# A change to a kernel

A Trainium2 kernel in raw Bass. Each change is traced through the code before it is run; then its result is given, and at the end why.

## The inputs

The reference program's inputs, by name, type and shape:

~~~text
L0_attn_hidden_states: float32 [16, 256, 128]
L0_attn_Wq: float32 [128, 128]
L0_attn_Wk: float32 [128, 128]
L0_attn_Wv: float32 [128, 128]
L0_attn_conv_q: float32 [128, 4]
L0_attn_conv_k: float32 [128, 4]
L0_attn_conv_v: float32 [128, 4]
L0_attn_Wb: float32 [4, 128]
L0_attn_Wmix: float32 [4, 128]
L0_attn_norm_w: float32 [32]
L0_attn_Wo: float32 [128, 128]
L0_ffn_Wq: float32 [128, 128]
L0_ffn_bq: float32 [128]
L0_ffn_Wk: float32 [128, 128]
L0_ffn_bk: float32 [128]
L0_ffn_Wv: float32 [128, 128]
L0_ffn_bv: float32 [128]
L0_ffn_Wo: float32 [128, 128]
L0_ffn_bo: float32 [128]
L0_ffn_gW: float32 [128, 8]
L0_ffn_gb: float32 [8]
L0_ffn_W1: float32 [8, 128, 256]
L0_ffn_b1: float32 [8, 256]
L0_ffn_W2: float32 [8, 256, 128]
L0_ffn_b2: float32 [8, 128]
L0_ffn_ln1_g: float32 [128]
L0_ffn_ln1_b: float32 [128]
L0_ffn_ln2_g: float32 [128]
L0_ffn_ln2_b: float32 [128]
L1_attn_w_in: float32 [128, 512]
L1_attn_conv_w: float32 [256, 1, 4]
L1_attn_conv_b: float32 [256]
L1_attn_w_B: float32 [256, 16]
L1_attn_w_C: float32 [16, 256]
L1_attn_w_out: float32 [256, 128]
L1_ffn_Wg: float32 [8, 128]
L1_ffn_W1: float32 [8, 256, 128]
L1_ffn_W2: float32 [8, 128, 256]
L1_ffn_W3: float32 [8, 256, 128]
L2_attn_w1: float32 [128, 128]
L2_attn_w2: float32 [128, 128]
L2_attn_v: float32 [128, 1]
L2_ffn_centroids: float32 [8, 128]
L2_ffn_ln_g: float32 [128]
L2_ffn_ln_b: float32 [128]
L2_ffn_w1: float32 [8, 128, 512]
L2_ffn_b1: float32 [8, 512]
L2_ffn_w2: float32 [8, 512, 128]
L2_ffn_b2: float32 [8, 128]
L3_attn_pos_embed: float32 [4, 256, 128]
L3_attn_W_Q: float32 [16, 128, 64]
L3_attn_b_Q: float32 [16, 64]
L3_attn_W_K: float32 [16, 128, 64]
L3_attn_b_K: float32 [16, 64]
L3_attn_W_V: float32 [16, 128, 64]
L3_attn_b_V: float32 [16, 64]
L3_attn_W_O: float32 [16, 64, 128]
L3_attn_b_O: float32 [128]
L3_ffn_gate_w: float32 [6, 128]
L3_ffn_gate_b: float32 [6]
L3_ffn_ew1: float32 [6, 128, 128]
L3_ffn_ew2: float32 [6, 128, 128]
L3_ffn_ew3: float32 [6, 128, 128]
L3_ffn_fc1: float32 [128, 128]
L3_ffn_fc2: float32 [128, 128]
L3_ffn_fc3: float32 [128, 128]
~~~

## The kernel

This version passes the check below. Parts that the changes do not touch are left out, as marked.

~~~python
from contextlib import ExitStack, contextmanager
import concourse.bass as bass
import numpy as np
from concourse import mybir
F32 = mybir.dt.float32
BF16 = mybir.dt.bfloat16
I32 = mybir.dt.int32
ALU = mybir.AluOpType
ACT = mybir.ActivationFunctionType
AX = mybir.AxisListType
P = 128
D = 128
BATCH = 16
SEQ = 256
TOK = BATCH * SEQ
BLK = TOK // P
GB = 4
GT = GB * P
GRP = TOK // GT
# ... lines 20 to 24 left out
        step = ctx.enter_context(nc.Fori(0, steps)) if steps > 1 else 0
# ... lines 26 to 35 left out
class Chain:
    def __init__(self, engine, sem):
        self.engine, self.sem, self.count = engine, sem, 0
    def __call__(self, instruction):
        self.count += 1
        instruction.then_inc(self.sem, 1)
        self.engine.wait_ge(self.sem, self.count)
class Memory:
    def __init__(self, nc, ctx):
        self.nc, self.ctx = nc, ctx
    def sb(self, name, shape, dt=F32):
        return self.ctx.enter_context(self.nc.sbuf_tensor(name, shape, dt))
    def psum(self, name, shape, dt=F32):
        return self.ctx.enter_context(self.nc.psum_tensor(name, shape, dt))
def opening(nc, c, m, h, pairs):
    with phase(nc, ["filled", "cut", "zero", "same", "clear", "loaded_sp", "loaded_act"]) as (block, _, sems):
        filled, cut, zero, same, clear, loaded_sp, loaded_act = sems
# ... lines 53 to 102 left out
WINDOW = 16
# ... lines 104 to 107 left out
        self.ident = mem.sb("ident", [P, P])
        self.ones = mem.sb("ones", [P, P])
        self.triu = mem.sb("triu", [P, P])
# ... lines 111 to 117 left out
        self.xnt = mem.sb("xn_ch", [P, TOK])
# ... lines 119 to 125 left out
        mem = Memory(nc, ctx)
        self.c, self.src, self.dst, self.dst_ch, self.gain, self.shift = c, src, dst, dst_ch, gain, shift
        self.combined, self.router, self.ready, self.banks = combined, router, ready, banks
        self.gate = mem.sb(name + "_gate", [P, 3, GB, D]) if combined else None
# ... lines 130 to 132 left out
        self.bias = mem.sb(name + "_bias", [P, GRP, GB])
# ... lines 134 to 180 left out
        y, spread = self.out(g), [P, GB, D]
# ... lines 182 to 263 left out
WAYS = 16
EXPONENT = 0x7F800000
GONE = 1e30
def experts(nc, c, st, name, src_ch, w_tok, n_exp, chunks, func, w1, w2, b1=None, w3=None, b2=None, residual=None, ready=(), spent=(),
            closing=None, late=(), out=None, fetch=(), fetched=None):
# ... lines 269 to 274 left out
        mem = Memory(nc, ctx)
# ... lines 276 to 281 left out
        py = [mem.psum(f"{name}_py{k}", [P, GB, D]) for k in range(2)]
# ... lines 283 to 470 left out
def top_two(nc, c, st, name, logits, gate_b, n_exp, w_tok, softmax, ready=()):
    with ExitStack() as ctx:
        mem = Memory(nc, ctx)
# ... lines 474 to 477 left out
        wide = [P, BLK, n_exp]
# ... lines 479 to 522 left out
CHUNK = 32
HEADS = 4
HD = 32
CPB = P // CHUNK
MATS = BLK * HEADS * CPB
NSEQ = GT // SEQ
class DeltaState:
    def __init__(self, nc, mem, st):
        self.same = mem.sb("gd_m_same", [P, P])
# ... lines 532 to 544 left out
    TAPS = 4
# ... lines 546 to 552 left out
        mem = Memory(nc, ctx)
# ... lines 554 to 559 left out
        gate = mem.sb("gp_gate", [P, CH * SG, 2 * HEADS])
# ... lines 561 to 690 left out
def recur(nc, c, st, m, w_o, norm_w, inv, eps, fetch, fetched):
    with ExitStack() as ctx:
        mem = Memory(nc, ctx)
# ... lines 694 to 701 left out
        state = mem.sb("gr_state", [P, CPB, SG, P])
# ... lines 703 to 706 left out
        py = mem.psum("gr_py", [P, SG, P])
# ... lines 708 to 714 left out
        with phase(nc, names) as (block, _, sems):
# ... lines 716 to 838 left out
            def _(act):
# ... lines 840 to 854 left out
                def save_back(t):
                    act.wait_ge(back_ready, t + 1)
                    act.activation(by_seq[:, :, t, :], py[:, :, :].rearrange("p g (j i) -> p (g j) i", i=CHUNK), ACT.Copy,
                                   scale=norm_w[:, 0:1]).then_inc(back_saved, 1)
# ... lines 859 to 877 left out
            def _(dve):
                link = Chain(dve, dve_step)
                spread = [P, SG, P]
                by_head = lambda t: t.rearrange("p g (h x) -> p g h x", h=HEADS)
                wide = [P, SG, HEADS, HD]
# ... lines 883 to 904 left out
                def scale(t):
# ... lines 906 to 926 left out
            def _(pool):
                by_head = lambda t: t.rearrange("p g (h x) -> p g h x", h=HEADS)
                wide = [P, SG, HEADS, HD]
# ... lines 930 to 945 left out
        with phase(nc, names) as (block, _, (out_ready, out_saved_act, out_saved_dve)):
# ... lines 947 to 955 left out
            def _(act):
                for n in range(0, 8, 2):
                    act.wait_ge(out_ready, n + 1)
                    act.activation(st.s[:, 4 * n:4 * n + 4, :], banks[n][:, :, :], ACT.Copy).then_inc(out_saved_act, 1)
# ... lines 960 to 966 left out
        heads, hd, row = 16, 8, 32
# ... lines 968 to 979 left out
        hd, row = 8, 32
# ... lines 981 to 988 left out
def layers01(nc, c, st, a, landed):
    E, F = 8, 256
    U = E * F // P
    with ExitStack() as ctx:
        mem = Memory(nc, ctx)
# ... lines 994 to 1000 left out
        heads_fetched, ffn_fetched, x_fetched = (ctx.enter_context(nc.semaphore("l0_" + n))
                                                 for n in ("heads_fetched", "ffn_fetched", "x_fetched"))
        with ExitStack() as inner:
            mem = Memory(nc, inner)
            w3 = mem.sb("l0_w_qkv", [P, 3, P])
            taps = mem.sb("l0_taps", [P, 3, 4 * P])
# ... lines 1007 to 1026 left out
            ffn = [(gw[:, :], a["L0_ffn_gW"]), (gb[:, :], a["L0_ffn_gb"]), (norms[:, 0, :], a["L0_ffn_ln1_g"]),
# ... lines 1028 to 1030 left out
        INNER, STATES, TAPS = 256, 16, 4
        PARTS = INNER // P
        E1, H1 = 8, 256
        mem = Memory(nc, ctx)
        next_gw = mem.sb("l1f_gw", [P, E1])
# ... lines 1036 to 1048 stand in the diff
            mem = Memory(nc, inner)
            w_tok = mem.sb("l0f_w_tok", [P, BLK, E])
# ... lines 1051 to 1062 left out
        mem = Memory(nc, ctx)
# ... lines 1064 to 1066 left out
        ffn = [(w1[:, :, :], a["L1_ffn_W1"]), (w3[:, :, :], a["L1_ffn_W3"]), (w2[:, :, :], a["L1_ffn_W2"])]
        sent = nc.dram_tensor("l1x_sent", (TOK, D), F32, kind="Internal").ap()
# ... lines 1069 to 1075 stand in the diff
    HEADS, HD, ROW = 16, 8, 32
    QUADS = HEADS // 4
# ... lines 1078 to 1107 left out
    with ExitStack() as ctx:
        mem = Memory(nc, ctx)
# ... lines 1110 to 1125 left out
        with phase(nc, names, spent=[fetched]) as (block, _, sems):
# ... lines 1127 to 1142 left out
            def _(pool):
# ... lines 1144 to 1149 left out
                wide = [P, CPB, CHUNK, CHUNK]
# ... lines 1151 to 1165 left out
            def _(pe):
# ... lines 1167 to 1202 left out
                def turn(n):
# ... lines 1204 to 1249 left out
            def _(act):
                act.wait_ge(fetched, count)
                def save_q(n):
# ... lines 1253 to 1256 left out
                    act.activation(q[:, (n // QUADS) % 2, s, :], px[:, 0, :], ACT.Identity, bias=bq[:, s:s + 1]).then_inc(q_saved, 1)
                def exp(n):
# ... lines 1259 to 1262 left out
                    act.activation(prob[:, (n // 2) % 2, pair, :, :].rearrange("p g t s -> p g (t s)"),
                                   pst[:, :, :, :].rearrange("p g t s -> p g (t s)"), ACT.Exp, scale=SCALE).then_inc(exp_ready, 1)
                def save_z(n):
                    act.wait_ge(pz_ready, z_turn["pv", n] + 1)
                    act.activation(z[:, n % 2, :], pz[:, 0, :], ACT.Copy).then_inc(pz_free, 1)
# ... lines 1268 to 1271 left out
                def save_flip(b):
                    act.wait_ge(pz_ready, z_turn["flip", b] + 1)
                    act.activation(zt[:, :], pz[:, 0, :], ACT.Identity, bias=bv[:, 0:1]).then_inc(pz_free, 1)
# ... lines 1275 to 1289 left out
            def _(dve):
# ... lines 1291 to 1298 left out
                def highest(m):
                    n = m // 2
                    dve.wait_ge(scores_ready, m + 1)
                    if n >= 2:
                        dve.wait_ge(px_ready, x_turn["turn", n - 2] + 1)
                    to = peak[:, n % 2, :, 2 * (m % 2):2 * (m % 2) + 2, HD].rearrange("p t g -> p g t")
                    dve.tensor_reduce(to, ps[m % 2][:, :, :, :], AX.X, ALU.max, negate=True).then_inc(max_ready, 1)
                def add_peak(n):
                    dve.wait_ge(px_ready, x_turn["turn", n] + 1)
# ... lines 1308 to 1324 left out
                for m in range(STEPS):
# ... lines 1326 to 1335 left out
                    for what, n in jobs(m):
                        if what == "turn":
                            add_peak(n)
                        if what == "out":
                            add_out(n)
# ... lines 1341 to 1368 stand in the diff
        base = mem.sb("l1c_base", [P, E, T])
        thr = mem.sb("l1c_thr", [P, E, T])
        reached = mem.sb("l1c_reached", [P, E, T, BLK])
        part = mem.sb("l1c_part", [P, E, T])
        over = mem.sb("l1c_over", [P, E, T])
        kept = mem.sb("l1c_kept", [P, E])
# ... lines 1375 to 1393 stand in the diff
            def _(sp):
                for to, what in fetch:
                    sp.dma_start(to, what).then_inc(fetched, 16)
                sp.dma_start(sent.rearrange("(b p) d -> p b d", p=P), st.xn[:, :, :]).then_inc(kept_in_dram, 16)
                sp.dma_start(made.rearrange("(b p) d -> p b d", p=P), c.zero[:, 0:1, 0:D].to_broadcast([P, BLK, D])).then_inc(kept_in_dram, 16)
                sp.wait_ge(kept_in_dram, 32)
# ... lines 1400 to 1445 stand in the diff
                        pe.wait_ge(o_saved, g)
                    for j in range(GB):
                        for n in range(CH):
# ... lines 1449 to 1457 stand in the diff
                    pe.matmul(p_count[:, 0:E], c.ones[:, :], part[:, :, 0], start=True, stop=True)
                    pe.wait_ge(tie_ready, 1)
                    pe.matmul(p_before, c.ones[:, :], seen[:, :, :], start=True, stop=False)
                    pe.matmul(p_before, behind[:, :], tie[:, :, :], start=False, stop=True).then_inc(before_ready, 1)
                def first_places():
                    pe.wait_ge(lane_ready, 1)
                    pe.matmul(p_count[:, 0:E], c.triu[:, :], kept[:, :], start=True, stop=True).then_inc(first_ready, 1)
# ... lines 1465 to 1579 stand in the diff
                    if n + 1 < ROUNDS:
# ... lines 1581 to 1586 stand in the diff
                    if n + 1 < ROUNDS:
                        dve.scalar_tensor_tensor(thr[:, :, :], kept[:, :].unsqueeze(2).to_broadcast(rows), width[:, n:n + 1], base[:, :, :],
                                                 ALU.mult, ALU.add)
                    step(dve.scalar_tensor_tensor(low[:, :], kept[:, :], width[:, n:n + 1], low[:, :], ALU.mult, ALU.add))
                def find_ties():
                    step(dve.tensor_tensor(tie[:, :, :], score[:, :, :], low[:, :].unsqueeze(2).to_broadcast(spread), ALU.is_ge))
                    step(dve.tensor_scalar(low[:, :], low[:, :], width[:, ROUNDS - 1:ROUNDS], None, ALU.add))
# ... lines 1594 to 1600 stand in the diff
                    room = reached[:, :, 0, :]
                    dve.wait_ge(before_ready, 1)
                    step(dve.tensor_scalar(need[:, :], p_count[:, 0:E], -1.0, float(COUNT), ALU.mult, ALU.add))
                    step(dve.tensor_tensor(room, p_before, need[:, :].unsqueeze(2).to_broadcast(spread), ALU.is_lt))
                    step(dve.tensor_tensor(room, room, tie[:, :, :], ALU.mult))
                    step(dve.tensor_tensor(chosen[:, :, :], chosen[:, :, :], room, ALU.add))
# ... lines 1607 to 1618 stand in the diff
                    step(dve.tensor_scalar(seen[:, :, :], seen[:, :, :], -1.0, None, ALU.add))
                    step(dve.tensor_scalar(r.high[:, :, :], seen[:, :, :], float(P), None, ALU.is_ge))
                    for n in range(2, GB):
# ... lines 1622 to 1669 stand in the diff
        self.quarter = mem.sb("l1x_quarter", [P, GB])
# ... lines 1671 to 1673 left out
        self.piece = mem.sb("l1x_piece", [P, n_exp, BLK, 3], BF16)
def gathered_experts(nc, c, st, r, sent, made, E, chunks, w1, w3, w2, ready, landed, spent):
    V = 5
    with ExitStack() as ctx:
        mem = Memory(nc, ctx)
# ... lines 1679 to 1684 left out
        rows = mem.sb("l1x_rows", [P, E, GB, D])
# ... lines 1686 to 1693 left out
        py = mem.psum("l1x_py", [P, GB, D])
# ... lines 1695 to 1697 left out
        with phase(nc, gathers + names, spent=spent) as (block, _, sems):
# ... lines 1699 to 1728 left out
            def _(pe):
# ... lines 1730 to 1737 left out
                def turn(e):
# ... lines 1739 to 1783 left out
            def _(dve):
                dve.wait_ge(*ready)
                link = Chain(dve, dve_step)
                def build(e):
                    if e >= 2:
                        dve.wait_ge(listed, e - 1)
                    wide = [P, BLK, GB]
# ... lines 1791 to 1810 left out
                def gate(u):
                    e, f = u // chunks, u % chunks
                    dve.wait_ge(act_ready, u + 1)
                    dve.wait_ge(h3_ready, u + 1)
                    if f == 0 and e >= 2:
                        dve.wait_ge(y_ready, e - 1)
                    dve.tensor_tensor(hidden[:, e % 2, f, :], ph3[u % 2][:, :], act_out[:, u % 2, :], ALU.mult).then_inc(hidden_ready, 1)
# ... lines 1818 to 1842 left out
def layer2_mix_and_choose(nc, c, st, band, w1, w2, v, ready, scores, chosen, slot, src_tok, sent, n_exp, count, spent):
# ... lines 1844 to 1849 left out
    PER = 8
    LEAD = 2
    TURNS = n_exp - 1
    ROUNDS = PER - 2
    T = WAYS - 1
    with ExitStack() as ctx:
        mem = Memory(nc, ctx)
        v_place = mem.sb("l2_v_place", [P, CHUNKS, WIDE])
        pick = mem.sb("l2_pick", [P, CHUNKS, KG])
        padded = mem.sb("l2_padded", [P, 2, WINDOW - 1 + SEQ])
        q = mem.sb("l2_q", [P, 2, SEQ])
        th = mem.sb("l2_tanh", [P, 2, WINDOW, SEQ])
        score = mem.sb("l2_score", [P, 2, SEQ])
# ... lines 1863 to 1871 left out
        biggest = mem.sb("l2c_biggest", [P, 1])
        bound = mem.sb("l2c_bound", [P, 1])
        index = mem.sb("l2c_index", [P, T])
        width = mem.sb("l2c_width", [P, ROUNDS])
        offsets = mem.sb("l2c_offsets", [P, ROUNDS, T])
        low = mem.sb("l2c_low", [P, 1])
        base = mem.sb("l2c_base", [P, T])
        thr = mem.sb("l2c_thr", [P, T])
        reached = mem.sb("l2c_reached", [P, T, BLK])
# ... lines 1881 to 1884 left out
        before = mem.sb("l2c_before", [P, BLK + 1])
        one = mem.sb("l2c_one", [P, n_exp * BLK])
        need = mem.sb("l2c_need", [P, 1])
# ... lines 1888 to 1891 left out
        p_count = mem.psum("l2c_count", [P, 4 * P])
# ... lines 1893 to 1925 left out
                def project(b):
                    if b >= 2:
                        pe.wait_ge(pq_saved, 2 * (b - 1))
                    x = st.xnt[:, b * SEQ:(b + 1) * SEQ]
                    pe.matmul(pp[b % 2][:, 0, :], w2[:, :], x, start=True, stop=True)
                    pe.matmul(pp[b % 2][:, 1, :], w1[:, :], x, start=True, stop=True).then_inc(proj_ready, 1)
# ... lines 1932 to 1963 left out
                def count_over(m, n):
                    e, s = divmod(CHUNKS * (m - LEAD) + n, PER)
                    if not 0 <= e < TURNS:
                        return
                    if s < ROUNDS:
                        pe.wait_ge(part_ready, (ROUNDS + 1) * e + s + 1)
                        pe.matmul(p_count[:, 0:T], c.ones[:, :], part[:, :], start=True, stop=True).then_inc(count_ready, 1)
                    elif s == ROUNDS:
                        pe.wait_ge(part_ready, (ROUNDS + 1) * (e + 1))
                        pe.matmul(p_count[:, 0:1], c.ones[:, :], part[:, 0:1], start=True, stop=True).then_inc(count_ready, 1)
                        pe.wait_ge(tie_ready, e + 1)
                        pe.matmul(p_before, c.ones[:, :], before[:, 0:BLK], start=True, stop=False)
                        pe.matmul(p_before, c.triu[:, :], tie[:, :], start=False, stop=True).then_inc(before_ready, 1)
# ... lines 1977 to 2021 left out
                def save_out(b):
                    act.wait_ge(out_ready, b + 1)
                    act.activation(st.s[:, 2 * b:2 * b + 2, :], po[:, :, :], ACT.Copy).then_inc(out_saved, 1)
# ... lines 2025 to 2078 left out
                def shift(g):
                    dve.wait_ge(score_turned, SET * (g + 1))
                    link(dve.tensor_reduce(small[:, :], pw[:, :, :], AX.X, ALU.max))
                    dve.tensor_tensor(prob[:, 2 * SET * g:2 * SET * (g + 1), :], pw[:, :, :],
                                      small[:, :].unsqueeze(2).to_broadcast([P, 2 * SET, WINDOW]), ALU.subtract).then_inc(shifted, 1)
                def share(g):
                    some = prob[:, 2 * SET * g:2 * SET * (g + 1), :]
                    dve.wait_ge(exp_ready, g + 1)
                    link(dve.tensor_reduce(small[:, :], some, AX.X, ALU.add))
                    link(dve.reciprocal(small[:, :], small[:, :]))
                    dve.tensor_tensor(some, some, small[:, :].unsqueeze(2).to_broadcast([P, 2 * SET, WINDOW]), ALU.mult)\
                       .then_inc(weight_ready, 1)
# ... lines 2091 to 2135 left out
                def count_back(e, s):
                    if s < ROUNDS:
                        dve.wait_ge(count_ready, (ROUNDS + 1) * e + s + 1)
                        step(dve.tensor_scalar(over[:, :], p_count[:, 0:T], count - 0.5, None, ALU.is_ge, ALU.add, accum_out=kept[:, :]))
                        if s + 1 < ROUNDS:
                            dve.scalar_tensor_tensor(thr[:, :], kept[:, 0:1].to_broadcast([P, T]), width[:, s:s + 1], base[:, :],
                                                     ALU.mult, ALU.add)
                        step(dve.scalar_tensor_tensor(low[:, :], kept[:, :], width[:, s:s + 1], low[:, :], ALU.mult, ALU.add))
# ... lines 2144 to 2186 left out
def layers23(nc, c, st, a, out, landed):
    E, F = 8, 512
# ... lines 2189 to 2191 left out
    with ExitStack() as ctx:
        mem = Memory(nc, ctx)
# ... lines 2194 to 2198 left out
        fetched, ffn_fetched = (ctx.enter_context(nc.semaphore("l2_" + n)) for n in ("fetched", "ffn_fetched"))
# ... lines 2200 to 2224 left out
        NEXT, HEADS, HD = 6, 16, 64
        PAIRS = HEADS // 2
        mem = Memory(nc, ctx)
# ... lines 2228 to 2231 left out
        next_fetched, next_ffn_fetched = (ctx.enter_context(nc.semaphore("l3_" + n)) for n in ("fetched", "ffn_fetched"))
# ... lines 2233 to 2253 left out
        mem = Memory(nc, ctx)
# ... lines 2255 to 2258 left out
def layer3_attention(nc, c, st, w, ready, fetch, fetched, spent):
    HEADS, HD = 16, 64
# ... lines 2261 to 2267 left out
        for what, n, at in PLAN:
# ... lines 2269 to 2275 left out
        mem = Memory(nc, ctx)
# ... lines 2277 to 2418 left out
                def save_z(g):
                    b, n = g // PAIRS, g % PAIRS
                    act.wait_ge(z_ready, g + 1)
                    if b >= 2 and n == 0:
                        act.wait_ge(job_ready, turn_of["out", b - 2, 0] + 1)
                    act.activation(z[:, b % 2, n, :], pz[:, 0:SEQ], ACT.Identity, bias=bv[:, n:n + 1]).then_inc(z_saved, 1)
# ... lines 2425 to 2491 left out
        mem = Memory(nc, ctx)
        made = nc.dram_tensor("l2x_made", (TOK, D), F32, kind="Internal").ap()
        rows = mem.sb("l2x_rows", [P, BLK, D])
# ... lines 2495 to 2500 left out
        py = [inner.enter_context(nc.psum_tensor(f"l2x_py{n}", [P, GB, D], F32)) for n in range(2)]
# ... lines 2502 to 2630 left out
CH = SEQ // CHUNK
SG = BATCH // CPB
def gated_stack(nc, a, out):
    with ExitStack() as ctx:
        mem = Memory(nc, ctx)
        c, st = Constants(mem), State(mem)
# ... lines 2637 to 2642 left out
def rows(b, n=128):
# ... lines 2644 to 2714 left out
    for name, array in layout({k: np.asarray(v) for k, v in inputs.items()}).items():
        array = np.ascontiguousarray(array)
# ... lines 2717 to 2722 left out
~~~

## The check

Each version is built for the chip and then run in the instruction-level simulator with its race detector on. The run must end, and the outputs must be finite and agree with the reference within bounds. A version can fail by a data race, a semaphore race, a deadlock, NaN or inf, wrong values, a read of memory that it has not written, or a refusal by the build. The simulator fills memory that was never written with NaN and refuses most reads of bytes that still belong to an earlier tile.

## Change 1, to the kernel above

~~~diff
--- before.py
+++ after.py
@@ -1036,13 +1036,16 @@
         score = mem.sb("l1f_score", [P, E1, BLK])
         next_fetched, next_ffn_fetched = (ctx.enter_context(nc.semaphore("l1_" + n)) for n in ("fetched", "ffn_fetched"))
         w_in = mem.sb("l1_w_in", [P, 2 * PARTS, P])
-        conv_w = mem.sb("l1_conv_w", [P, PARTS, TAPS])
+        taps = mem.sb("l1_taps", [P, P, PARTS, TAPS])
         conv_b = mem.sb("l1_conv_b", [P, PARTS])
-        w_b = mem.sb("l1_w_b", [P, PARTS, STATES])
-        w_c = mem.sb("l1_w_c", [STATES, PARTS, P])
+        w_b = mem.sb("l1_w_b", [P, PARTS, 2 * STATES])
+        w_c = mem.sb("l1_w_c", [3 * STATES, PARTS, P])
         w_out = mem.sb("l1_w_out", [P, PARTS, D])
-        next_fetch = [(next_gw[:, :], a["L1_ffn_Wg"]), (w_in[:, :, :], a["L1_attn_w_in"]), (conv_w[:, :, :], a["L1_attn_conv_w"]),
-                      (conv_b[:, :], a["L1_attn_conv_b"]), (w_b[:, :, :], a["L1_attn_w_B"]), (w_c[:, :, :], a["L1_attn_w_C"]),
+        next_fetch = [(next_gw[:, :], a["L1_ffn_Wg"]), (w_in[:, :, :], a["L1_attn_w_in"]),
+                      (taps[:, :, :, :].rearrange("p c n k -> p (c n k)"),
+                       a["L1_attn_conv_w"].rearrange("c n k -> (c n k)").unsqueeze(0).to_broadcast([P, INNER * TAPS])),
+                      (conv_b[:, :], a["L1_attn_conv_b"]), (w_b[:, :, 0:STATES], a["L1_attn_w_B"]),
+                      (w_c[0:STATES, :, :], a["L1_attn_w_C"]), (w_c[2 * STATES:, :, :], a["L1_attn_w_C"]),
                       (w_out[:, :, :], a["L1_attn_w_out"])]
         next_ready = (next_fetched, 16 * len(next_fetch))
         with ExitStack() as inner:
@@ -1069,7 +1072,7 @@
         made = nc.dram_tensor("l1x_made", (TOK, D), F32, kind="Internal").ap()
         r = Routes(mem, E1)
         chosen = mem.sb("l1f_chosen", [P, E1, BLK])
-        layer1_mix_and_choose(nc, c, st, (w_in, conv_w, conv_b, w_b, w_c, w_out), next_ready, ffn, next_ffn_fetched, [next_fetched],
+        layer1_mix_and_choose(nc, c, st, (w_in, taps, conv_b, w_b, w_c, w_out), next_ready, ffn, next_ffn_fetched, [next_fetched],
                               score, chosen, r, sent, made)
         gathered_experts(nc, c, st, r, sent, made, E1, H1 // P, w1, w3, w2, (next_ffn_fetched, 16 * len(ffn)), landed, [next_ffn_fetched])
 def attention16(nc, c, st, m, h, inv, eps, at, fetched, count):
@@ -1341,28 +1344,35 @@
 def layer1_mix_and_choose(nc, c, st, w, ready, fetch, fetched, spent, score, chosen, r, sent, made):
     INNER, STATES, TAPS = 256, 16, 4
     CH = INNER // P
-    PAD = TAPS - 1
     NSEQ = GT // SEQ
+    ROWS = 32
     E, T, ROUNDS = 8, 3, 12
     COUNT = TOK // E
     with ExitStack() as ctx:
         mem = Memory(nc, ctx)
-        w_in, conv_w, conv_b, w_b, w_c, w_out = w
-        padded = mem.sb("l1_padded", [P, 2, CH, NSEQ, PAD + SEQ])
-        conv = mem.sb("l1_conv", [P, 2, CH, NSEQ, SEQ])
-        zs = mem.sb("l1_zs", [P, 3, CH, GT])
-        decay = mem.sb("l1_decay", [STATES, SEQ])
-        drive = mem.sb("l1_drive", [STATES, 2, NSEQ, SEQ])
-        state = mem.sb("l1_state", [STATES, 2, NSEQ, SEQ])
+        w_in, taps, conv_b, w_b, w_c, w_out = w
+        w_x = mem.sb("l1_w_x", [P, CH, TAPS, P])
+        xc = mem.sb("l1_xc", [P, 2, CH, NSEQ, SEQ])
+        zs = mem.sb("l1_zs", [P, 2, CH, GT])
+        decay = mem.sb("l1_decay", [NSEQ * ROWS, SEQ])
+        drive = mem.sb("l1_drive", [NSEQ * ROWS, 2, SEQ])
+        state = mem.sb("l1_state", [NSEQ * ROWS, 2, SEQ])
         yz = mem.sb("l1_yz", [P, 2, CH, GT])
-        p_in = [mem.psum(f"l1_p_in{n}", [P, NSEQ, SEQ]) for n in range(2 * CH)]
-        p_b = mem.psum("l1_p_b", [STATES, NSEQ, SEQ])
-        p_y = mem.psum("l1_p_y", [P, GT])
+        p_x = [mem.psum(f"l1_p_x{n}", [P, NSEQ, SEQ]) for n in range(CH)]
+        p_z = mem.psum("l1_p_z", [P, GT])
+        p_b = mem.psum("l1_p_b", [NSEQ * ROWS, SEQ])
+        p_y = [mem.psum(f"l1_p_y{n}", [P, NSEQ, SEQ]) for n in range(CH)]
         p_count = mem.psum("l1c_count", [P, 4 * P])
         p_before = p_count[:, 2 * P:2 * P + E * BLK].rearrange("p (e b) -> p e b", e=E)
-        biggest = mem.sb("l1c_biggest", [P, 1])
-        bound = mem.sb("l1c_bound", [P, 1])
+        p_o = mem.psum("l1_p_o", [P, GB, D])
+        own = mem.sb("l1c_own", [P, E + 1])
+        top = mem.sb("l1c_top", [E + 1, 1])
+        diagonal = mem.sb("l1c_diagonal", [E + 1, E + 1])
+        tops = mem.sb("l1c_tops", [P, E + 1])
+        bound = tops[:, E:E + 1]
+        expo = mem.sb("l1s_expo", [P, E, BLK])
         index = mem.sb("l1c_index", [P, T])
+        unit = mem.sb("l1c_unit", [P, ROUNDS])
         width = mem.sb("l1c_width", [P, ROUNDS])
         offsets = mem.sb("l1c_offsets", [P, ROUNDS, T])
         low = mem.sb("l1c_low", [P, E])
@@ -1375,19 +1385,16 @@
         tie = mem.sb("l1c_tie", [P, E, BLK])
         seen = mem.sb("l1c_seen", [P, E, BLK])
         need = mem.sb("l1c_need", [P, E])
-        best = mem.sb("l1s_best", [P, E])
-        top = mem.sb("l1s_top", [P, E])
         fresh = mem.sb("l1s_fresh", [P, E, BLK])
         behind = mem.sb("l1s_behind", [P, P])
-        p_o = mem.psum("l1_p_o", [P, GB, D])
-        names = ["l1_" + n for n in ("set", "in_ready", "x_saved", "tap_ready", "z_saved", "dve_step", "conv_ready", "xc_ready",
+        names = ["l1_" + n for n in ("set", "taps_ready", "x_ready", "z_ready", "z_saved", "xc_ready",
                                      "b_ready", "drive_ready", "state_ready", "y_ready", "yz_ready", "o_ready", "o_saved", "row_set",
-                                     "biggest_ready", "bound_ready", "best_ready", "top_ready", "choose_step", "part_ready", "count_ready",
+                                     "own_ready", "own_turned", "diagonal_ready", "tops_ready", "choose_step", "part_ready", "count_ready",
                                      "tie_ready", "before_ready", "shifted", "exp_ready", "lane_ready", "first_ready", "share_ready",
                                      "sum_ready", "kept_in_dram")]
         with phase(nc, names, spent=spent) as (block, _, sems):
-            (set_, in_ready, x_saved, tap_ready, z_saved, dve_step, conv_ready, xc_ready, b_ready, drive_ready, state_ready,
-             y_ready, yz_ready, o_ready, o_saved, row_set, biggest_ready, bound_ready, best_ready, top_ready, choose_step, part_ready,
+            (set_, taps_ready, x_ready, z_ready, z_saved, xc_ready, b_ready, drive_ready, state_ready,
+             y_ready, yz_ready, o_ready, o_saved, row_set, own_ready, own_turned, diagonal_ready, tops_ready, choose_step, part_ready,
              count_ready, tie_ready, before_ready, shifted, exp_ready, lane_ready, first_ready, share_ready, sum_ready,
              kept_in_dram) = sems
             @block.sync
@@ -1400,46 +1407,59 @@
             @block.gpsimd
             def _(pool):
                 exact = dict(channel_multiplier=0, allow_small_or_imprecise_dtypes=True)
-                pool.memset(padded[:, :, :, :, :], 0.0).then_inc(set_, 1)
+                pool.wait_ge(*ready)
+                pool.memset(w_b[:, :, STATES:], 0.0).then_inc(taps_ready, 1)
+                for n in range(CH):
+                    pool.tensor_tensor(w_x[:, n, :, :], taps[:, :, n, :].rearrange("p c k -> p k c"), w_in[:, n, :].unsqueeze(1).to_broadcast([P, TAPS, P]), ALU.mult)\
+                        .then_inc(taps_ready, 1)
+                pool.iota(index[:, :], pattern=[[1, T]], base=1, **exact).then_inc(set_, 1)
+                for n in range(ROUNDS):
+                    pool.memset(unit[:, n:n + 1], 4.0 / (T + 1) ** (n + 1)).then_inc(set_, 1)
                 pool.memset(decay[:, :], 0.9).then_inc(set_, 1)
-                pool.iota(index[:, :], pattern=[[1, T]], base=1, **exact).then_inc(row_set, 1)
-                pool.wait_ge(biggest_ready, 1)
-                pool.partition_all_reduce(bound[:, :], biggest[:, :], P, bass.bass_isa.ReduceOp.max).then_inc(bound_ready, 1)
-                pool.wait_ge(best_ready, 1)
-                pool.partition_all_reduce(top[:, :], best[:, :], P, bass.bass_isa.ReduceOp.max).then_inc(top_ready, 1)
                 pool.memset(fresh[:, :, :], 1.0).then_inc(row_set, 1)
                 pool.iota(r.column[:, :], pattern=[[1, P]], base=0, **exact).then_inc(row_set, 1)
                 pool.iota(r.quarter[:, :], pattern=[[1, GB]], base=0, **exact).then_inc(row_set, 1)
                 pool.iota(r.number[:, :, 0], pattern=[[1, BLK]], base=0, **exact).then_inc(row_set, 1)
                 pool.iota(r.number[:, :, 1], pattern=[[0, BLK]], base=0, channel_multiplier=1, allow_small_or_imprecise_dtypes=True)\
                     .then_inc(row_set, 1)
-                pool.wait_ge(row_set, 6)
+                pool.wait_ge(row_set, 5)
                 pool.memset(fresh[:, :, 0:1], 0.0).then_inc(row_set, 1)
             @block.tensor
             def _(pe):
                 pe.wait_ge(*ready)
-                def project(g):
-                    for n in range(2 * CH):
-                        if g >= 1:
-                            if n < CH:
-                                pe.wait_ge(tap_ready, CH * (g - 1) + n + 1)
-                            else:
-                                pe.wait_ge(z_saved, CH * (g - 1) + n - CH + 1)
-                        pe.matmul(p_in[n][:, :, :], w_in[:, n, :], st.xnt[:, g * GT:(g + 1) * GT], start=True, stop=True)\
-                          .then_inc(in_ready, 1)
+                x_at = st.xnt[:, :].rearrange("p (s l) -> p s l", s=BATCH)
+                def convolve(g, n):
+                    if g == 0:
+                        pe.wait_ge(taps_ready, n + 2)
+                    else:
+                        pe.wait_ge(xc_ready, CH * (g - 1) + n + 1)
+                    for lag in range(TAPS):
+                        ins = pe.matmul(p_x[n][:, :, lag:], w_x[:, n, TAPS - 1 - lag, :],
+                                        x_at[:, g * NSEQ:(g + 1) * NSEQ, 0:SEQ - lag], start=(lag == 0), stop=(lag == TAPS - 1),
+                                        skip_group_check=True)
+                    ins.then_inc(x_ready, 1)
+                def project(g, n):
+                    if CH * g + n >= 1:
+                        pe.wait_ge(z_saved, CH * g + n)
+                    pe.matmul(p_z[:, :], w_in[:, CH + n, :], st.xnt[:, g * GT:(g + 1) * GT], start=True, stop=True).then_inc(z_ready, 1)
                 def drive_in(g):
                     if g >= 1:
                         pe.wait_ge(drive_ready, g)
                     for n in range(CH):
                         pe.wait_ge(xc_ready, CH * g + n + 1)
-                        ins = pe.matmul(p_b[:, :, :], w_b[:, n, :], conv[:, g % 2, n, :, :], start=(n == 0), stop=(n == CH - 1))
+                        for s in range(NSEQ):
+                            ins = pe.matmul(p_b[s * ROWS:(s + 1) * ROWS, :], w_b[:, n, :], xc[:, g % 2, n, s, :],
+                                            start=(n == 0), stop=(n == CH - 1), skip_group_check=True)
                     ins.then_inc(b_ready, 1)
-                def read_out(g, n):
-                    if n == 0:
-                        pe.wait_ge(state_ready, NSEQ * (g + 1))
-                    if CH * g + n >= 1:
-                        pe.wait_ge(yz_ready, CH * g + n)
-                    pe.matmul(p_y[:, :], w_c[:, n, :], state[:, g % 2, :, :], start=True, stop=True).then_inc(y_ready, 1)
+                def read_out(g):
+                    pe.wait_ge(state_ready, g + 1)
+                    if g >= 1:
+                        pe.wait_ge(yz_ready, CH * g)
+                    for turn in range(CH):
+                        for s in range(NSEQ):
+                            n, seq = (s + turn) % CH, slice(s * ROWS, s * ROWS + STATES)
+                            ins = pe.matmul(p_y[n][:, s, :], w_c[seq, n, :], state[seq, g % 2, :], start=True, stop=True)
+                    ins.then_inc(y_ready, 1)
                 def mix_out(g):
                     pe.wait_ge(yz_ready, CH * (g + 1))
                     if g >= 1:
@@ -1449,9 +1469,15 @@
                             ins = pe.matmul(p_o[:, j, :], yz[:, g % 2, n, j * P:(j + 1) * P], w_out[:, n, :],
                                             start=(n == 0), stop=(n == CH - 1))
                     ins.then_inc(o_ready, 1)
-                def count_over(r):
-                    if r < ROUNDS:
-                        pe.wait_ge(part_ready, r + 1)
+                def turn_own():
+                    pe.wait_ge(own_ready, 1)
+                    pe.transpose(p_count[0:E + 1, 0:P], own[:, :], c.ident[:, :]).then_inc(own_turned, 1)
+                def spread_tops():
+                    pe.wait_ge(diagonal_ready, 1)
+                    pe.matmul(p_count[:, P:P + E + 1], c.ones[0:E + 1, :], diagonal[:, :], start=True, stop=True).then_inc(tops_ready, 1)
+                def count_over(n):
+                    if n < ROUNDS:
+                        pe.wait_ge(part_ready, n + 1)
                         pe.matmul(p_count[:, 0:E * T], c.ones[:, :], part[:, :, :], start=True, stop=True).then_inc(count_ready, 1)
                 def settle_ties():
                     pe.wait_ge(part_ready, ROUNDS + 1)
@@ -1465,115 +1491,117 @@
                 def sums():
                     pe.wait_ge(share_ready, 1)
                     pe.matmul(p_count[:, 2 * E:3 * E], c.ones[:, :], need[:, :], start=True, stop=True).then_inc(sum_ready, 1)
-                for m in range(GRP + 3):
-                    count_over(2 * m)
+                project(0, 0)
+                turn_own()
+                spread_tops()
+                for m in range(GRP + 1):
                     if m < GRP:
-                        project(m)
-                    if 0 <= m - 2 < GRP:
-                        read_out(m - 2, 0)
-                    count_over(2 * m + 1)
-                    if 0 <= m - 1 < GRP:
-                        drive_in(m - 1)
+                        convolve(m, 0)
+                    if m >= 1:
+                        count_over(2 * m)
+                    if 1 <= m < GRP:
+                        project(m, 0)
+                    if m >= 1:
+                        read_out(m - 1)
+                    if m < GRP:
+                        convolve(m, 1)
+                    if m == GRP - 2:
+                        settle_ties()
                     if m == GRP - 1:
-                        settle_ties()
-                    if 0 <= m - 2 < GRP:
-                        read_out(m - 2, 1)
-                    if 0 <= m - 3 < GRP:
-                        mix_out(m - 3)
-                    if m == GRP:
                         first_places()
-                    if m == GRP + 2:
+                    if m == 0:
+                        count_over(0)
+                    if m < GRP:
+                        project(m, 1)
+                    if m >= 1:
+                        count_over(2 * m + 1)
+                    if m < GRP:
+                        drive_in(m)
+                    if m == 0:
+                        count_over(1)
+                    if m >= 1:
+                        mix_out(m - 1)
+                    if m == GRP - 1:
                         sums()
             @block.scalar
             def _(act):
                 act.wait_ge(*ready)
-                def save_x(g):
-                    for n in range(CH):
-                        act.wait_ge(in_ready, 2 * CH * g + n + 1)
-                        if g >= 2:
-                            act.wait_ge(conv_ready, CH * (g - 2) + n + 1)
-                            act.wait_ge(b_ready, g - 1)
-                        act.activation(padded[:, g % 2, n, :, PAD:], p_in[n][:, :, :], ACT.Copy).then_inc(x_saved, 1)
-                        act.activation(conv[:, g % 2, n, :, :], p_in[n][:, :, :], ACT.Copy, scale=conv_w[:, n, PAD:TAPS])\
-                           .then_inc(tap_ready, 1)
-                def save_z(g):
-                    for n in range(CH):
-                        act.wait_ge(in_ready, 2 * CH * g + CH + n + 1)
-                        if g >= 3:
-                            act.wait_ge(yz_ready, CH * (g - 3) + n + 1)
-                        act.activation(zs[:, g % 3, n, :].rearrange("p (a b) -> p a b", a=NSEQ), p_in[CH + n][:, :, :], ACT.Silu)\
-                           .then_inc(z_saved, 1)
-                def activate(g):
-                    for n in range(CH):
-                        act.wait_ge(conv_ready, CH * g + n + 1)
-                        act.activation(conv[:, g % 2, n, :, :], conv[:, g % 2, n, :, :], ACT.Silu, bias=conv_b[:, n:n + 1])\
-                           .then_inc(xc_ready, 1)
+                def save_z(g, n):
+                    act.wait_ge(z_ready, CH * g + n + 1)
+                    if g >= 2:
+                        act.wait_ge(yz_ready, CH * (g - 2) + n + 1)
+                    act.activation(zs[:, g % 2, n, :], p_z[:, :], ACT.Silu).then_inc(z_saved, 1)
+                def activate(g, n):
+                    act.wait_ge(x_ready, CH * g + n + 1)
+                    if g >= 2:
+                        act.wait_ge(b_ready, g - 1)
+                    act.activation(xc[:, g % 2, n, :, :], p_x[n][:, :, :], ACT.Silu, bias=conv_b[:, n:n + 1]).then_inc(xc_ready, 1)
                 def save_drive(g):
                     act.wait_ge(b_ready, g + 1)
                     if g >= 2:
-                        act.wait_ge(state_ready, NSEQ * (g - 1))
-                    act.activation(drive[:, g % 2, :, :], p_b[:, :, :], ACT.Copy, scale=0.1).then_inc(drive_ready, 1)
+                        act.wait_ge(state_ready, g - 1)
+                    act.activation(drive[:, g % 2, :], p_b[:, :], ACT.Copy, scale=0.1).then_inc(drive_ready, 1)
                 def save_out(g):
                     act.wait_ge(o_ready, g + 1)
                     act.activation(st.s[:, g * GB:(g + 1) * GB, :], p_o[:, :, :], ACT.Copy).then_inc(o_saved, 1)
-                act.wait_ge(set_, 2)
-                for m in range(GRP + 3):
-                    if m < GRP:
-                        save_x(m)
-                        save_z(m)
+                act.wait_ge(shifted, 1)
+                act.activation(expo[:, :, :], expo[:, :, :], ACT.Exp).then_inc(exp_ready, 1)
+                for m in range(GRP + 2):
+                    if m == 0:
+                        save_z(0, 0)
                     if 0 <= m - 1 < GRP:
                         save_drive(m - 1)
+                    if 0 <= m - 2 < GRP:
+                        save_out(m - 2)
                     if m < GRP:
-                        activate(m)
-                    if 0 <= m - 3 < GRP:
-                        save_out(m - 3)
-                    if m == GRP + 1:
-                        act.wait_ge(shifted, 1)
-                        act.activation(score[:, :, :], score[:, :, :], ACT.Exp).then_inc(exp_ready, 1)
+                        activate(m, 0)
+                        if m >= 1:
+                            save_z(m, 0)
+                        activate(m, 1)
+                        save_z(m, 1)
             @block.vector
             def _(dve):
                 dve.wait_ge(*ready)
-                link = Chain(dve, dve_step)
-                def convolve(g, n):
-                    dve.wait_ge(x_saved, CH * g + n + 1)
-                    dve.wait_ge(tap_ready, CH * g + n + 1)
-                    out = conv[:, g % 2, n, :, :]
-                    for k in range(PAD):
-                        ins = dve.scalar_tensor_tensor(out, padded[:, g % 2, n, :, k:k + SEQ], conv_w[:, n, k:k + 1], out,
-                                                       ALU.mult, ALU.add)
-                        if k < PAD - 1:
-                            link(ins)
-                    ins.then_inc(conv_ready, 1)
+                step = Chain(dve, choose_step)
+                wide, spread, rows = [P, E, T, BLK], [P, E, BLK], [P, E, T]
                 def scan(g):
                     dve.wait_ge(drive_ready, g + 1)
                     if g >= 2:
-                        dve.wait_ge(y_ready, CH * (g - 1))
-                    for s in range(NSEQ):
-                        dve.tensor_tensor_scan(state[:, g % 2, s, :], decay[:, :], drive[:, g % 2, s, :], 0.0, ALU.mult, ALU.add)\
-                           .then_inc(state_ready, 1)
+                        dve.wait_ge(y_ready, g - 1)
+                    dve.tensor_tensor_scan(state[:, g % 2, :], decay[:, :], drive[:, g % 2, :], 0.0, ALU.mult, ALU.add)\
+                       .then_inc(state_ready, 1)
                 def gate(g, n):
-                    dve.wait_ge(y_ready, CH * g + n + 1)
+                    dve.wait_ge(y_ready, g + 1)
                     dve.wait_ge(z_saved, CH * g + n + 1)
                     if g >= 2:
                         dve.wait_ge(o_ready, g - 1)
-                    dve.tensor_tensor(yz[:, g % 2, n, :], p_y[:, :], zs[:, g % 3, n, :], ALU.mult).then_inc(yz_ready, 1)
-                step = Chain(dve, choose_step)
-                wide, spread, rows = [P, E, T, BLK], [P, E, BLK], [P, E, T]
+                    dve.tensor_tensor(yz[:, g % 2, n, :], p_y[n][:, :, :].rearrange("p s l -> p (s l)"), zs[:, g % 2, n, :], ALU.mult)\
+                       .then_inc(yz_ready, 1)
+                def extremes():
+                    dve.tensor_reduce(own[:, 0:E], score[:, :, :], AX.X, ALU.max)
+                    step(dve.tensor_reduce(own[:, E:], score[:, :, :], AX.XY, ALU.max, apply_absolute_value=True))
+                    dve.tensor_scalar(own[:, E:], own[:, E:], 1e-30, None, ALU.max).then_inc(own_ready, 1)
+                    step(dve.tensor_scalar(behind[:, :], c.triu[:, :], -1.0, None, ALU.add))
+                    dve.wait_ge(set_, ROUNDS + 2)
+                    step(dve.tensor_tensor(offsets[:, :, :], unit[:, :].unsqueeze(2).to_broadcast([P, ROUNDS, T]),
+                                           index[:, :].unsqueeze(1).to_broadcast([P, ROUNDS, T]), ALU.mult))
+                    dve.wait_ge(own_turned, 1)
+                    step(dve.tensor_reduce(top[:, :], p_count[0:E + 1, 0:P], AX.X, ALU.max))
+                    dve.tensor_scalar(diagonal[:, :], c.ident[0:E + 1, 0:E + 1], top[:, :], None, ALU.mult).then_inc(diagonal_ready, 1)
                 def set_up():
-                    dve.wait_ge(bound_ready, 1)
-                    step(dve.tensor_scalar(bound[:, :].bitcast(I32), bound[:, :].bitcast(I32), EXPONENT, None, ALU.bitwise_and))
-                    step(dve.tensor_scalar(bound[:, :], bound[:, :], 2.0, None, ALU.mult))
-                    dve.wait_ge(row_set, 1)
-                    for n in range(ROUNDS):
-                        ins = dve.tensor_scalar(width[:, n:n + 1], bound[:, :], 2.0 / (T + 1) ** (n + 1), None, ALU.mult)
-                    step(ins)
-                    for n in range(ROUNDS):
-                        ins = dve.tensor_scalar(offsets[:, n, :], index[:, :], width[:, n:n + 1], None, ALU.mult)
-                    step(ins)
-                    step(dve.tensor_scalar(low[:, :], bound[:, 0:1].to_broadcast([P, E]), -1.0, None, ALU.mult))
+                    dve.wait_ge(tops_ready, 1)
+                    step(dve.tensor_copy(tops[:, :], p_count[:, P:P + E + 1]))
+                    dve.tensor_tensor(expo[:, :, :], score[:, :, :], tops[:, 0:E].unsqueeze(2).to_broadcast(spread), ALU.subtract)\
+                       .then_inc(shifted, 1)
+                    step(dve.tensor_scalar(bound.bitcast(I32), bound.bitcast(I32), EXPONENT, None, ALU.bitwise_and))
+                    dve.tensor_scalar(width[:, :], unit[:, :], bound, None, ALU.mult)
+                    dve.tensor_scalar(low[:, :], bound.to_broadcast([P, E]), -2.0, None, ALU.mult)
+                    step(dve.tensor_scalar(offsets[:, :, :], offsets[:, :, :], bound, None, ALU.mult))
                     step(dve.tensor_tensor(thr[:, :, :], low[:, :].unsqueeze(2).to_broadcast(rows),
                                            offsets[:, 0, :].unsqueeze(1).to_broadcast(rows), ALU.add))
                 def count_front(n):
+                    if n >= ROUNDS:
+                        return
                     step(dve.tensor_tensor(reached[:, :, :, :], score[:, :, :].unsqueeze(2).to_broadcast(wide),
                                            thr[:, :, :].unsqueeze(3).to_broadcast(wide), ALU.is_ge))
                     dve.tensor_reduce(part[:, :, :], reached[:, :, :, :], AX.X, ALU.add).then_inc(part_ready, 1)
@@ -1581,6 +1609,8 @@
                         dve.tensor_tensor(base[:, :, :], low[:, :].unsqueeze(2).to_broadcast(rows),
                                           offsets[:, n + 1, :].unsqueeze(1).to_broadcast(rows), ALU.add)
                 def count_back(n):
+                    if n >= ROUNDS:
+                        return
                     dve.wait_ge(count_ready, n + 1)
                     step(dve.tensor_scalar(over[:, :, :], p_count[:, 0:E * T].rearrange("p (e t) -> p e t", e=E), COUNT - 0.5, None, ALU.is_ge))
                     step(dve.tensor_reduce(kept[:, :], over[:, :, :], AX.X, ALU.add))
@@ -1594,7 +1624,7 @@
                     step(dve.tensor_tensor(chosen[:, :, :], score[:, :, :], low[:, :].unsqueeze(2).to_broadcast(spread), ALU.is_ge))
                     dve.tensor_reduce(part[:, :, 0], chosen[:, :, :], AX.X, ALU.add).then_inc(part_ready, 1)
                     step(dve.tensor_tensor(tie[:, :, :], tie[:, :, :], chosen[:, :, :], ALU.subtract))
-                    dve.wait_ge(row_set, 7)
+                    dve.wait_ge(row_set, 6)
                     dve.tensor_tensor_scan(seen[:, :, :].rearrange("p e b -> p (e b)"), fresh[:, :, :].rearrange("p e b -> p (e b)"),
                                            tie[:, :, :].rearrange("p e b -> p (e b)"), 0.0, ALU.mult, ALU.add).then_inc(tie_ready, 1)
                 def take_ties():
@@ -1607,12 +1637,11 @@
                     step(dve.tensor_tensor_scan(seen[:, :, :].rearrange("p e b -> p (e b)"), fresh[:, :, :].rearrange("p e b -> p (e b)"),
                                                 chosen[:, :, :].rearrange("p e b -> p (e b)"), 0.0, ALU.mult, ALU.add))
                     dve.tensor_copy(kept[:, :], seen[:, :, BLK - 1]).then_inc(lane_ready, 1)
-                def shift():
-                    dve.wait_ge(top_ready, 1)
-                    dve.tensor_tensor(score[:, :, :], score[:, :, :], top[:, :].unsqueeze(2).to_broadcast(spread), ALU.subtract)\
-                       .then_inc(shifted, 1)
+                def weigh_chosen():
+                    dve.wait_ge(exp_ready, 1)
+                    step(dve.tensor_tensor(expo[:, :, :], expo[:, :, :], chosen[:, :, :], ALU.mult))
+                    dve.tensor_reduce(need[:, :], expo[:, :, :], AX.X, ALU.add).then_inc(share_ready, 1)
                 def find_places():
-                    q = reached[:, :, 0, :]
                     dve.wait_ge(first_ready, 1)
                     step(dve.tensor_tensor(seen[:, :, :], seen[:, :, :], p_count[:, 0:E].unsqueeze(2).to_broadcast(spread), ALU.add))
                     step(dve.tensor_tensor(seen[:, :, :], seen[:, :, :], chosen[:, :, :], ALU.mult))
@@ -1622,48 +1651,33 @@
                         step(dve.scalar_tensor_tensor(r.high[:, :, :], seen[:, :, :], float(n * P), r.high[:, :, :], ALU.is_ge, ALU.add))
                     step(dve.scalar_tensor_tensor(r.lane[:, :, :], r.high[:, :, :], -float(P), seen[:, :, :], ALU.mult, ALU.add))
                 def share():
-                    dve.wait_ge(exp_ready, 1)
-                    step(dve.tensor_tensor(score[:, :, :], score[:, :, :], chosen[:, :, :], ALU.mult))
-                    dve.tensor_reduce(need[:, :], score[:, :, :], AX.X, ALU.add).then_inc(share_ready, 1)
                     dve.wait_ge(sum_ready, 1)
                     step(dve.reciprocal(need[:, :], p_count[:, 2 * E:3 * E]))
-                    step(dve.tensor_tensor(score[:, :, :], score[:, :, :], need[:, :].unsqueeze(2).to_broadcast(spread), ALU.mult))
+                    step(dve.tensor_tensor(expo[:, :, :], expo[:, :, :], need[:, :].unsqueeze(2).to_broadcast(spread), ALU.mult))
                     for n in range(3):
-                        step(dve.tensor_copy(r.piece[:, :, :, n], score[:, :, :]))
+                        step(dve.tensor_copy(r.piece[:, :, :, n], expo[:, :, :]))
                         if n < 2:
-                            step(dve.tensor_tensor(score[:, :, :], score[:, :, :], r.piece[:, :, :, n], ALU.subtract))
-                step(dve.tensor_reduce(biggest[:, :], score[:, :, :], AX.XY, ALU.max, apply_absolute_value=True))
-                dve.tensor_scalar(biggest[:, :], biggest[:, :], 1e-30, None, ALU.max).then_inc(biggest_ready, 1)
-                dve.tensor_reduce(best[:, :], score[:, :, :], AX.X, ALU.max).then_inc(best_ready, 1)
-                dve.tensor_scalar(behind[:, :], c.triu[:, :], -1.0, None, ALU.add)
-                dve.wait_ge(set_, 2)
+                            step(dve.tensor_tensor(expo[:, :, :], expo[:, :, :], r.piece[:, :, :, n], ALU.subtract))
+                extremes()
                 set_up()
-                for m in range(GRP + 3):
-                    if 2 * m < ROUNDS:
-                        count_front(2 * m)
-                    if 0 <= m - 2 < GRP:
-                        gate(m - 2, 0)
-                    if m < GRP:
-                        convolve(m, 0)
-                    if 2 * m < ROUNDS:
-                        count_back(2 * m)
-                        count_front(2 * m + 1)
-                    if m < GRP:
-                        convolve(m, 1)
+                for m in range(GRP + 1):
+                    if m >= 1:
+                        scan(m - 1)
+                    count_front(2 * m)
+                    if m == GRP - 2:
+                        find_ties()
+                    if m >= 1:
+                        gate(m - 1, 0)
+                        gate(m - 1, 1)
+                    count_back(2 * m)
+                    count_front(2 * m + 1)
+                    count_back(2 * m + 1)
+                    if m == GRP - 2:
+                        take_ties()
                     if m == GRP - 1:
-                        find_ties()
-                    if 0 <= m - 2 < GRP:
-                        gate(m - 2, 1)
-                    if 0 <= m - 1 < GRP:
-                        scan(m - 1)
-                    if 2 * m < ROUNDS:
-                        count_back(2 * m + 1)
-                    if m == GRP - 1:
-                        take_ties()
-                        shift()
-                    if m == GRP:
+                        weigh_chosen()
                         find_places()
-                share()
+                        share()
 class Routes:
     def __init__(self, mem, n_exp):
         self.column = mem.sb("l1x_column", [P, P])
~~~

### Trace

1. The diff in order.
   - Weights: `conv_w` becomes `taps` [P,P,2,4]. `w_b` widens to 32 columns. `w_c` has 48 rows, loaded twice. There are eight fetches, counted by `len(next_fetch)`.
   - Buffers: `padded`, `conv` and the old `biggest`/`best`/`top` go. `w_x`, `xc`, `expo`, `own`, `top`, `diagonal`, `tops` and `unit` come. `drive` and `state` move to 64 partitions.
   - PSUM: `p_x` ×2, `p_z`, `p_b` [64,256], `p_y` ×2, `p_count`, `p_o`.
   - Pool: builds `w_x`, zeroes `w_b[:, :, 16:]`, and loses both all-reduces.
   - PE: the convolution becomes four accumulating matmuls; new `turn_own`, `spread_tops` and packed `read_out`.
   - ACT: exp moves to the front.
   - DVE: new `extremes`, `weigh_chosen` and loop order; `share_ready` now fires before `find_places`.

2. Are the new names and counts consistent? `names` has 30 entries and the unpack has 30. `set_` receives 1 + 12 + 1 = 14, matching `ROUNDS + 2`. `row_set` reaches 5, Pool waits 5, then 6 matches `find_ties`. These agree.

3. Does the convolution keep its values? `w_x[:, n, k, c]` is `taps[:, c, n, k]` times `w_in[:, n, c]`. Lag 0 uses tap 3 and covers all 512 columns with `start=True`. Lags 1 to 3 write `p_x[n][:, :, lag:]` from `0:SEQ-lag`, adding per sequence. This equals the old tap k reading `padded` at k. The first trip waits `taps_ready` at n + 2; Pool increments for the `w_b` memset and then each `w_x`, so 2 and 3 are the right values.

4. Is any row read unwritten? `w_c` rows 0–15 and 32–47 are loaded; `seq` is 0:16 or 32:48. `w_b` columns 16–31 are zeroed before the first convolve, so all 64 rows of `p_b`, `drive` and `state` are defined. `decay` is set on 64 rows, covered by `dve.wait_ge(set_, ROUNDS + 2)`.

5. Do the accumulation groups clear each other in `p_b`? The groups for s = 0 and s = 1 are on partitions 0–31 and 32–63. The Trainium skill's PSUM page makes the clear per bank and quadrant, so both survive to n = 1. In `read_out` each matmul is its own group on its own columns.

6. Row tiles in `read_out`: the order is (row 0, y0), (row 32, y1), (row 0, y1), (row 32, y0). Matmuls two and three use different row tiles and the same bank `p_y[1]`, with no wait between. The skill's PSUM page says such writes may not coincide. The third shares row tile 0 with the first, so overlap is at most the tail of the second. It is a hazard on the chip; whether the simulator models it is not shown.

7. Does the threshold setup hold? `own` is complete at `own_ready`. The transpose puts it in `p_count[0:9, 0:128]`, DVE reduces that to `top`, and only then does `diagonal_ready` let PE write columns 128–136. `tops` is copied under `step`. `unit` is 4/4^(n+1), equal to the old doubled bound times 2/4^(n+1); `low` is −2·bound. The values match.

8. Can it lock? ACT starts on `shifted`, which needs PE's `turn_own` and `spread_tops`, ahead of any ACT wait. At m = 0, `project(0,1)` waits `z_saved` 1 from `save_z(0,0)`. At m = 1, `read_out(0)` waits `state_ready` 1 from `scan(0)`, fed by `save_drive(0)`; `project(1,1)` waits `z_saved` 3 from `save_z(1,0)`. At m = 6, `settle_ties` waits `part_ready` 13 from `find_ties`, after `read_out(5)`. At m = 7, `first_places` and `sums` need no later DVE work. Last trip m = 8: `scan(7)`, `read_out(7)`, `mix_out(7)`, then ACT m = 9 saves. No cycle appears.

9. Slot reuse at g = 2: `xc` by `b_ready` 1, `zs` by `yz_ready` 1 and 2, `drive` by `state_ready` 1, `state` by `y_ready` 1, `yz` by `o_ready` 1, `p_y` by `yz_ready` 4. Each covers the reader of trip 0.

10. Space: in the mixing phase `padded`, the third `zs` and half of `drive` and `state` free about 16 KiB, against about 9 KiB gained. In layer 0, `taps` adds about 4 KiB, a total that cannot be formed. `p_b` fills half a bank; the allocator's rounding is not printed.

11. Which waits protect `p_count` now? Before, `find_places()` ran first and `share()` then raised `share_ready`, so `sums` followed the DVE read of `p_count[:, 0:E]`. Now `weigh_chosen()` raises `share_ready` from the reduce into `need`, and `find_places()` afterwards reads `p_count[:, 0:E]`.
   - PE's `sums` waits only for `pe.wait_ge(share_ready, 1)` and then writes `p_count[:, 2 * E:3 * E]`.
   - Could another wait order them? At m = 7 PE runs `first_places`, `project(7,1)`, `drive_in(7)`, `mix_out(6)`, `sums`. `mix_out(6)` waits `yz_ready` 14, raised by `gate(6,1)` before `weigh_chosen`. `drive_in(7)` depends on ACT. None waits for the DVE read.
   - `first_ready` orders the read after the earlier write, not before the later one.

12. Columns 0–7 and 16–23 are disjoint, but both lie in one bank and the same partitions. The skill's PSUM page says a TensorE write and a VectorE read of one bank × quadrant collide whichever columns they touch. The stored columns 0–7 would survive, as `start=True` clears bits, not data. In time, `mix_out(6)` may push `sums` later, but that is schedule, not order.

13. Weighing: data flow, counts and values close; the doubtful places are the lost order between `sums` and `find_places`, certain as a missing edge, and the adjacent row tiles in `p_y[1]`, merely possible. Both are PSUM bank conflicts. The first is the likelier report, unless the detector compares only bytes or actual overlap in time, in which case the version would pass.

Verdict before the run: it fails with a data race (chance of passing: 42 in 100).

### Result

The version failed with a data race.

~~~text
PsumBankConflict: PSUM bank conflict (core 0): PE WRITE(l1_p_y1) and the earlier PE WRITE(l1_p_y1) both use PSUM bank 5, partitions 0-31, and nothing orders them: the earlier instruction is PE instruction #4971 and engine PE is only synchronized with PE instructions through #4963. PSUM collision: two Tensor Engine matmuls from different row tiles (stationary operands at SBUF partitions 32 and 0, tiling mode 32x128) write the same PSUM bank quadrant (partitions 0-127 and 0-127) without ordering. The PE array runs different row tiles of one tiling mode concurrently; on trn2 this is NRT error 1004 (PSUM_COLLISION) at 4 or more fp32 columns per matmul and silently wrong sums at 1-2 columns.
Prior Instruction I-11237 :  PE Matmult out=[dt.float32@l1_p_y1_set+256:[[512, 128], [1, 256]]] in=[dt.float32@l1_state_set+16384:[[512, 16], [1, 256]], dt.float32@l1_w_c_set+8320:[[256, 16], [1, 128]]] start_tensor_calc=True stop_tensor_calc=True tile_size=(32, 128) tile_position=(32, 0) 
Current Instruction I-11238 :  PE Matmult out=[dt.float32@l1_p_y1_set:[[512, 128], [1, 256]]] in=[dt.float32@l1_state_set:[[512, 16], [1, 256]], dt.float32@l1_w_c_set+128:[[256, 16], [1, 128]]] start_tensor_calc=True stop_tensor_calc=True tile_size=(32, 128) tile_position=(0, 0) 
~~~

## Trying a fix

Step 6 found it: I-11237 (row tile 32) and I-11238 (row tile 0) both write bank 5, `l1_p_y1`. Each row tile needs its own bank, so banks must go by sequence. The missing edge of step 11 is mended too: `share_ready` must follow the `p_count` read.

~~~diff
--- before.py
+++ after.py
@@ -1362,5 +1362,5 @@
         p_z = mem.psum("l1_p_z", [P, GT])
         p_b = mem.psum("l1_p_b", [NSEQ * ROWS, SEQ])
-        p_y = [mem.psum(f"l1_p_y{n}", [P, NSEQ, SEQ]) for n in range(CH)]
+        p_y = [mem.psum(f"l1_p_y{s}", [P, CH, SEQ]) for s in range(NSEQ)]
         p_count = mem.psum("l1c_count", [P, 4 * P])
         p_before = p_count[:, 2 * P:2 * P + E * BLK].rearrange("p (e b) -> p e b", e=E)
@@ -1456,8 +1456,8 @@
                     if g >= 1:
                         pe.wait_ge(yz_ready, CH * g)
-                    for turn in range(CH):
+                    for n in range(CH):
                         for s in range(NSEQ):
-                            n, seq = (s + turn) % CH, slice(s * ROWS, s * ROWS + STATES)
-                            ins = pe.matmul(p_y[n][:, s, :], w_c[seq, n, :], state[seq, g % 2, :], start=True, stop=True)
+                            seq = slice(s * ROWS, s * ROWS + STATES)
+                            ins = pe.matmul(p_y[s][:, n, :], w_c[seq, n, :], state[seq, g % 2, :], start=True, stop=True)
                     ins.then_inc(y_ready, 1)
                 def mix_out(g):
@@ -1530,5 +1530,5 @@
                     act.wait_ge(z_ready, CH * g + n + 1)
                     if g >= 2:
-                        act.wait_ge(yz_ready, CH * (g - 2) + n + 1)
+                        act.wait_ge(yz_ready, NSEQ * (g - 1))
                     act.activation(zs[:, g % 2, n, :], p_z[:, :], ACT.Silu).then_inc(z_saved, 1)
                 def activate(g, n):
@@ -1571,10 +1571,11 @@
                     dve.tensor_tensor_scan(state[:, g % 2, :], decay[:, :], drive[:, g % 2, :], 0.0, ALU.mult, ALU.add)\
                        .then_inc(state_ready, 1)
-                def gate(g, n):
+                def gate(g, s):
+                    at = slice(s * SEQ, (s + 1) * SEQ)
                     dve.wait_ge(y_ready, g + 1)
-                    dve.wait_ge(z_saved, CH * g + n + 1)
+                    dve.wait_ge(z_saved, CH * (g + 1))
                     if g >= 2:
                         dve.wait_ge(o_ready, g - 1)
-                    dve.tensor_tensor(yz[:, g % 2, n, :], p_y[n][:, :, :].rearrange("p s l -> p (s l)"), zs[:, g % 2, n, :], ALU.mult)\
+                    dve.tensor_tensor(yz[:, g % 2, :, at], p_y[s][:, :, :], zs[:, g % 2, :, at], ALU.mult)\
                        .then_inc(yz_ready, 1)
                 def extremes():
@@ -1641,8 +1642,8 @@
                     dve.wait_ge(exp_ready, 1)
                     step(dve.tensor_tensor(expo[:, :, :], expo[:, :, :], chosen[:, :, :], ALU.mult))
+                    dve.wait_ge(first_ready, 1)
+                    step(dve.tensor_tensor(seen[:, :, :], seen[:, :, :], p_count[:, 0:E].unsqueeze(2).to_broadcast(spread), ALU.add))
                     dve.tensor_reduce(need[:, :], expo[:, :, :], AX.X, ALU.add).then_inc(share_ready, 1)
                 def find_places():
-                    dve.wait_ge(first_ready, 1)
-                    step(dve.tensor_tensor(seen[:, :, :], seen[:, :, :], p_count[:, 0:E].unsqueeze(2).to_broadcast(spread), ALU.add))
                     step(dve.tensor_tensor(seen[:, :, :], seen[:, :, :], chosen[:, :, :], ALU.mult))
                     step(dve.tensor_scalar(seen[:, :, :], seen[:, :, :], -1.0, None, ALU.add))
~~~

Row tile 0 now writes only `p_y[0]` and row tile 32 only `p_y[1]`. Each `gate` covers both channel parts of one sequence, so `save_z` waits for both gates of g - 2 and `gate` for both `z_saved` counts; two increments per group remain and no cycle appears. `sums` follows the read of `p_count`. No space is added. The first fault stopped the run early, so a later fault or wrong values may still show. Chance of passing: 82 in 100.

The patched version passed the check.

The run confirms that the patched version passes; it was not run on a chip. The patch cures the fault. "Each row tile needs its own bank" is too strong: an order would also do. Row tile 0 also writes `p_count`, in `spread_tops`, so "only `p_y[0]`" holds within `read_out`. The changed `save_z` wait adds no new order: `mix_out(g - 2)` already waits for both gates before `project(g, 0)`. No run tested the `share_ready` hunk alone.

## Why change 1 failed

The rule comes from the message and the Trainium skill's PSUM page: different row tiles may not access one PSUM bank at the same time, and software must order them. Disjoint columns do not help, and at 256 columns a chip is exposed too. Before the change both sequences sat at start partition 0, in one matmul per `n`, so there was one row tile, and `yz_ready` stood between successive writes of `p_y`.

The trace in hindsight. Step 6 decided it: it found the exact pair, and the run settles its open doubt whether the simulator models it. Step 13 ranked it second, "merely possible", behind the `sums`/`find_places` edge. Step 6's "overlap is at most the tail of the second" is supported by nothing shown as a bound and is no order in any case: that the first and third share row tile 0 does not order the third after the second. Step 5's sentence on `read_out` considered only groups, not row tiles. The missing edge of step 11 was not reported in the failing run, which stopped earlier; the patched version moves the `p_count` read ahead of `share_ready`, which supplies it. Whether the checker would have flagged it was not run. Step 10 rested on left-out totals.

To carry over. When small-K matmuls are packed at different SBUF start partitions, list for each PSUM bank quadrant which row tiles of one tiling mode write it: two row tiles in one bank quadrant need an order between them even at disjoint columns, or a bank per row tile.
